# Dropout prologue and per-group ordering on the Vector engine in a residual GNN layer with layer norm (raw Bass, fp32)

A Trainium2 kernel in raw Bass, reviewed for correctness before it was run.

## The reference

~~~python
import numpy as np
import jax
import jax.numpy as jnp
def _softmax(x, axis=-1):
    return jax.nn.softmax(x, axis=axis)
def _gelu(x):
    return jax.nn.gelu(x, approximate=True)
def _silu(x):
    return jax.nn.silu(x)
def _sigmoid(x):
    return jax.nn.sigmoid(x)
def _layernorm(x, axis=-1, eps=1e-05):
    m = jnp.mean(x, axis=axis, keepdims=True)
    v = jnp.var(x, axis=axis, keepdims=True)
    return (x - m) / jnp.sqrt(v + eps)
def _scatter_add(tgt, idx, src, axis=0):
    return tgt.at[idx].add(src)
def _segment_sum(src, seg, n):
    return jax.ops.segment_sum(src, seg, n)
kernel_name = 'mk_adj_resnorm_d1_adj_r2_46d33d'
def setup_inputs(seed: int=0):
    np.random.seed(seed)
    _w = jnp.asarray
    def _rec_inputs():
        import jax
        import jax.numpy as jnp
        _gk = jax.random.key(seed)
        x = -0.000929 + 1 * jax.random.normal(jax.random.fold_in(_gk, 1), (8192, 64), jnp.float32)
        _a = jax.random.bernoulli(jax.random.fold_in(_gk, 2), 0.000488281, (8192, 8192))
        _a = jnp.logical_or(_a, jnp.swapaxes(_a, -1, -2))
        _a = jnp.logical_or(_a, jnp.eye(8192, dtype=bool))
        _af = _a.astype(jnp.float32)
        _af = _af * jax.random.uniform(jax.random.fold_in(_gk, 3), (8192, 8192), jnp.float32, 0.05, 1)
        adj = _af
        return (x, adj)
    x, adj = _rec_inputs()
    def _L0_gnn_setup():
        import jax, jax.numpy as jnp
        import numpy as np
        P_DROP = 0.1
        key = jax.random.key(seed)
        k1, k2, k3 = jax.random.split(key, 3)
        N, D = (8192, 64)
        x = jax.random.normal(k1, (N, D), dtype=jnp.float32)
        adj = jax.random.uniform(k2, (N, N), dtype=jnp.float32)
        u = jax.random.uniform(k3, (N, D), dtype=jnp.float32)
        return {'x': x, 'adj': adj, 'u': u}
    _L0_gnn_all = _L0_gnn_setup()
    _L0_gnn_in = {k: v for k, v in _L0_gnn_all.items() if k in ('u',)}
    del _L0_gnn_all
    return {'x': x, 'adj': adj, 'L0_gnn_u': _L0_gnn_in['u']}
def reference(x, adj, L0_gnn_u):
    import jax
    import jax.numpy as jnp
    def _L0_gnn_ref(x, adj, u):
        import jax, jax.numpy as jnp
        import numpy as np
        P_DROP = 0.1
        keep = (u >= P_DROP).astype(x.dtype)
        x_drop = x * keep / (1.0 - P_DROP)
        return jnp.matmul(adj, x_drop)
    x = _layernorm(x + _L0_gnn_ref(x, adj, L0_gnn_u), axis=-1)
    return x
_drawn_inputs = setup_inputs
def setup_inputs(seed=0):
    import zlib
    import numpy as np
    out = dict(_drawn_inputs(seed))
    spreads = {}
    factors = {}
    for name, (base, spread) in spreads.items():
        noise = np.random.default_rng([zlib.crc32(name.encode()), seed]).standard_normal(out[name].shape)
        drawn = base * np.exp(spread * noise) if base else spread * noise
        out[name] = jnp.asarray(drawn.astype(out[name].dtype))
    for name, factor in factors.items():
        out[name] = (out[name] * factor).astype(out[name].dtype)
    return out
~~~

## The kernel before

This version failed with a data race:

~~~text
RaceCondition: Single-core race (core 0)
WRITE(x_kept) without proper synchronization with prior op READ(x_kept) which is DVE instruction #2, but this WRITE is only synchronized with DVE instructions through #1.
Prior Instruction I-485 : DVE TensorScalarPtr wait:S[kept_ready]>=1 out=[dt.float32@x_drop_set:[[4096, 128], [1, 1024]]] in=[dt.float32@x_kept_set:[[1024, 128], [1, 1024]], 1.1111111111111112] op0=AluOpType.mult reverse0=False op1=AluOpType.bypass reverse1=False apply_transpose=False is_tensor_scalar_addr=False is_scalar_tensor_tensor=False is_tensor_tensor_scan=False negate_second_output=False  update:S[drop_ready]++1
Current Instruction I-487 : DVE TensorScalarPtr wait:S[x_loaded1]>=32 out=[dt.float32@x_kept_set:[[1024, 128], [1, 1024]]] in=[dt.float32@u_nat_set+1024:[[4096, 128], [1, 1024]], 0.1, dt.float32@x_nat_set+1024:[[4096, 128], [1, 1024]]] op0=AluOpType.is_ge reverse0=False op1=AluOpType.mult reverse1=False apply_transpose=False is_tensor_scalar_addr=False is_scalar_tensor_tensor=True is_tensor_tensor_scan=False negate_second_output=False  update:S[kept_ready]++1
~~~

~~~python
import concourse.bass as bass
from concourse import mybir
from contextlib import ExitStack
N = 8192
D = 64
P = 128
KT = N // P
CG = 1024
HALF = CG // 2
G = N // CG
R = CG // P
TC = 2
NC = KT // TC
SLOTS = 16
PIECES = 4
PT = KT // PIECES
PIECE = PT * D
P_DROP = 0.1
EPS = 1e-5
def build(nc: bass.Bass, x: bass.AP, adj: bass.AP, u: bass.AP, out: bass.AP):
    fp32 = mybir.dt.float32
    ALU = mybir.AluOpType
    ACT = mybir.ActivationFunctionType
    x_rows = x.rearrange("(p t) d -> p (t d)", p=P)
    u_rows = u.rearrange("(p t) d -> p (t d)", p=P)
    out_rows = out.rearrange("(p t) d -> p (t d)", p=P)
    with ExitStack() as ctx:
        def sb(name, shape):
            return ctx.enter_context(nc.sbuf_tensor(name, shape, fp32))
        def sem(name):
            return ctx.enter_context(nc.semaphore(name))
        adj_ring = sb("adj_ring", [P, SLOTS, TC * CG])
        x_nat = sb("x_nat", [P, KT * D])
        u_nat = sb("u_nat", [P, KT * D])
        x_kept = sb("x_kept", [P, PIECE])
        x_drop = sb("x_drop", [P, KT * D])
        identity = sb("identity", [P, P])
        acc_sb = sb("acc_sb", [P, HALF])
        summed = sb("summed", [P, R * D])
        stats = sb("stats", [P, R, 6])
        gap = sb("gap", [P, R])
        within = sb("within", [P, R])
        between = sb("between", [P, R])
        squares = sb("squares", [P, R])
        twice_mean = sb("twice_mean", [P, R])
        mean = sb("mean", [P, R])
        eps = sb("eps", [P, 1])
        std = sb("std", [P, R])
        rstd = sb("rstd", [P, R])
        normed = sb("normed", [P, R * D])
        acc = ctx.enter_context(nc.psum_tensor("acc", [P, HALF], fp32))
        back = [ctx.enter_context(nc.psum_tensor(f"back{b}", [P, HALF], fp32)) for b in range(2)]
        chunk_loaded = [sem(f"chunk_loaded{s}") for s in range(SLOTS)]
        chunk_used = sem("chunk_used")
        x_loaded = [sem(f"x_loaded{i}") for i in range(PIECES)]
        kept_ready = sem("kept_ready")
        drop_ready = sem("drop_ready")
        zeros_ready = sem("zeros_ready")
        identity_ready = sem("identity_ready")
        acc_ready = sem("acc_ready")
        acc_copied = sem("acc_copied")
        back_ready = sem("back_ready")
        sum_ready = sem("sum_ready")
        stats_ready = sem("stats_ready")
        gap_ready = sem("gap_ready")
        parts_ready = sem("parts_ready")
        between_ready = sem("between_ready")
        squares_ready = sem("squares_ready")
        eps_ready = sem("eps_ready")
        std_ready = sem("std_ready")
        rstd_ready = sem("rstd_ready")
        normed_ready = sem("normed_ready")
        out_stored = sem("out_stored")
        block = ctx.enter_context(nc.Block())
        @block.sync
        def _(sp):
            for s in range(SLOTS):
                sp.dma_start(adj_ring[:, s, :], adj[s]).then_inc(chunk_loaded[s], 16)
            with sp.Fori(1, G * NC // SLOTS) as turn:
                for s in range(SLOTS):
                    sp.wait_ge(chunk_used, (turn - 1) * SLOTS + s + 1)
                    sp.dma_start(adj_ring[:, s, :], adj[turn * SLOTS + s]).then_inc(chunk_loaded[s], 16)
        @block.gpsimd
        def _(pool):
            nc.gpsimd.memset(eps[:], EPS).then_inc(eps_ready, 1)
            nc.gpsimd.memset(identity[:], 0.0).then_inc(zeros_ready, 1)
            pool.wait_ge(zeros_ready, 1)
            nc.gpsimd.affine_select(out=identity[:], in_=identity[:], compare_op=ALU.not_equal, fill=1.0,
                                    base=0, pattern=[[-1, P]], channel_multiplier=1).then_inc(identity_ready, 1)
        @block.scalar
        def _(act):
            for i in range(PIECES):
                cols = slice(i * PIECE, (i + 1) * PIECE)
                act.dma_start(x_nat[:, cols], x_rows[:, cols]).then_inc(x_loaded[i], 16)
                act.dma_start(u_nat[:, cols], u_rows[:, cols]).then_inc(x_loaded[i], 16)
            act.wait_ge(eps_ready, 1)
            with act.Fori(0, G) as g:
                act.wait_ge(acc_ready, g + 1)
                act.wait_ge(back_ready, g * 2)
                for b in range(2):
                    cols = slice(b * HALF // 2, (b + 1) * HALF // 2)
                    nc.scalar.copy(acc_sb[:, cols], acc[:, cols]).then_inc(acc_copied, 1)
                act.wait_ge(squares_ready, g + 1)
                nc.scalar.activation(std[:], squares[:], ACT.Sqrt, scale=1.0 / D, bias=eps[:]).then_inc(std_ready, 1)
                act.wait_ge(normed_ready, g + 1)
                act.dma_start(out_rows[:, bass.ds(g * (R * D), R * D)], normed[:]).then_inc(out_stored, 16)
            act.wait_ge(out_stored, 16 * G)
        @block.tensor
        def _(pe):
            pe.wait_ge(identity_ready, 1)
            with pe.Fori(0, G) as g:
                for k in range(NC):
                    if k * TC % PT == 0:
                        pe.wait_ge(drop_ready, k * TC // PT + 1)
                    slot = k % SLOTS
                    pe.wait_ge(chunk_loaded[slot], (g * (NC // SLOTS) + k // SLOTS + 1) * 16)
                    for tt in range(TC):
                        t = k * TC + tt
                        w = x_drop[:, t * D:(t + 1) * D]
                        for h in range(2):
                            m = adj_ring[:, slot, tt * CG + h * HALF:tt * CG + (h + 1) * HALF]
                            last = nc.tensor.matmul(acc[h * D:(h + 1) * D, :], w, m,
                                                    start=(t == 0), stop=(t == KT - 1))
                    last.then_inc(chunk_used, 1)
                pe.wait_ge(chunk_used, (g + 1) * NC)
                pe.sem_inc(acc_ready, 1)
                for b in range(2):
                    pe.wait_ge(acc_copied, g * 2 + b + 1)
                    pe.wait_ge(sum_ready, g * 2)
                    for c in range(2):
                        last = nc.tensor.transpose(back[b][:, c * P:(c + 1) * P],
                                                   acc_sb[:, (b * 2 + c) * P:(b * 2 + c + 1) * P], identity[:])
                    last.then_inc(back_ready, 1)
        @block.vector
        def _(dve):
            for i in range(PIECES):
                cols = slice(i * PIECE, (i + 1) * PIECE)
                dve.wait_ge(x_loaded[i], 32)
                nc.vector.scalar_tensor_tensor(out=x_kept[:], in0=u_nat[:, cols], scalar=P_DROP,
                                               in1=x_nat[:, cols], op0=ALU.is_ge, op1=ALU.mult
                                               ).then_inc(kept_ready, 1)
                dve.wait_ge(kept_ready, i + 1)
                nc.vector.tensor_scalar(x_drop[:, cols], x_kept[:], 1.0 / (1.0 - P_DROP), None,
                                        ALU.mult).then_inc(drop_ready, 1)
            with dve.Fori(0, G) as g:
                width = R * D // 2
                for b in range(2):
                    dve.wait_ge(back_ready, g * 2 + b + 1)
                    cols = slice(b * width, (b + 1) * width)
                    nc.vector.tensor_tensor(summed[:, cols], back[b][:, 0:width],
                                            x_nat[:, bass.ds(g * (R * D) + b * width, width)],
                                            ALU.add).then_inc(sum_ready, 1)
                for r in range(R):
                    if r % (R // 2) == 0:
                        dve.wait_ge(sum_ready, g * 2 + r // (R // 2) + 1)
                    last = nc.vector.bn_stats(stats[:, r, :], summed[:, r * D:(r + 1) * D])
                last.then_inc(stats_ready, 1)
                m0, q0, m1, q1 = (stats[:, :, i] for i in (1, 2, 4, 5))
                dve.wait_ge(stats_ready, g + 1)
                nc.vector.tensor_tensor(gap[:], m0, m1, ALU.subtract).then_inc(gap_ready, 1)
                nc.vector.tensor_tensor(within[:], q0, q1, ALU.add)
                nc.vector.tensor_tensor(twice_mean[:], m0, m1, ALU.add).then_inc(parts_ready, 1)
                dve.wait_ge(gap_ready, g + 1)
                nc.vector.scalar_tensor_tensor(out=between[:], in0=gap[:], scalar=D / 4, in1=gap[:],
                                               op0=ALU.mult, op1=ALU.mult).then_inc(between_ready, 1)
                dve.wait_ge(parts_ready, g + 1)
                nc.vector.tensor_scalar(mean[:], twice_mean[:], 0.5, None, ALU.mult)
                dve.wait_ge(between_ready, g + 1)
                nc.vector.tensor_tensor(squares[:], within[:], between[:], ALU.add).then_inc(squares_ready, 1)
                dve.wait_ge(std_ready, g + 1)
                nc.vector.reciprocal(rstd[:], std[:]).then_inc(rstd_ready, 1)
                dve.wait_ge(rstd_ready, g + 1)
                dve.wait_ge(out_stored, g * 16)
                for r in range(R):
                    last = nc.vector.tensor_scalar(normed[:, r * D:(r + 1) * D], summed[:, r * D:(r + 1) * D],
                                                   mean[:, r:r + 1], rstd[:, r:r + 1],
                                                   ALU.subtract, ALU.mult)
                last.then_inc(normed_ready, 1)
def kernel(x, adj, L0_gnn_u):
    import numpy as np
    import concourse.bacc as bacc
    from concourse.bass_utils import run_bass_kernel_spmd
    x, adj, u = np.asarray(x), np.asarray(adj), np.asarray(L0_gnn_u)
    chunks = adj.reshape(P, G, R // 2, 2, P, NC, TC).transpose(1, 5, 4, 6, 3, 2, 0)
    chunks = np.ascontiguousarray(chunks).reshape(G * NC, P, TC * CG)
    arrays = {"x": x, "adj_chunks": chunks, "u": u}
    nc = bacc.Bacc("TRN2", target_bir_lowering=False, num_devices=1)
    args = [nc.dram_tensor(name, a.shape, mybir.dt.from_np(a.dtype), kind="ExternalInput").ap()
            for name, a in arrays.items()]
    out = nc.dram_tensor("out", (N, D), mybir.dt.float32, kind="ExternalOutput").ap()
    build(nc, *args, out)
    r = run_bass_kernel_spmd(nc, [arrays], core_ids=[0])
    return r.results[0]["out"]
~~~

## The change

The kernel computes layernorm(x + adj @ dropout(x)) in eight groups of 1024 output rows, streaming pre-arranged adjacency chunks through a 16-slot ring. This version drops the shared `x_kept` scratch buffer. Each quarter of the masked x is written straight into its own columns of `x_drop` and then scaled there in place. Each group on the Vector engine now starts by waiting for the previous group's `normed_ready`, so that the single-buffered work tiles can be written again.

~~~diff
--- before.py
+++ after.py
@@ -31,9 +31,8 @@
             return ctx.enter_context(nc.semaphore(name))
         adj_ring = sb("adj_ring", [P, SLOTS, TC * CG])
         x_nat = sb("x_nat", [P, KT * D])
         u_nat = sb("u_nat", [P, KT * D])
-        x_kept = sb("x_kept", [P, PIECE])
         x_drop = sb("x_drop", [P, KT * D])
         identity = sb("identity", [P, P])
         acc_sb = sb("acc_sb", [P, HALF])
         summed = sb("summed", [P, R * D])
@@ -135,16 +134,17 @@
         def _(dve):
             for i in range(PIECES):
                 cols = slice(i * PIECE, (i + 1) * PIECE)
                 dve.wait_ge(x_loaded[i], 32)
-                nc.vector.scalar_tensor_tensor(out=x_kept[:], in0=u_nat[:, cols], scalar=P_DROP,
+                nc.vector.scalar_tensor_tensor(out=x_drop[:, cols], in0=u_nat[:, cols], scalar=P_DROP,
                                                in1=x_nat[:, cols], op0=ALU.is_ge, op1=ALU.mult
                                                ).then_inc(kept_ready, 1)
                 dve.wait_ge(kept_ready, i + 1)
-                nc.vector.tensor_scalar(x_drop[:, cols], x_kept[:], 1.0 / (1.0 - P_DROP), None,
+                nc.vector.tensor_scalar(x_drop[:, cols], x_drop[:, cols], 1.0 / (1.0 - P_DROP), None,
                                         ALU.mult).then_inc(drop_ready, 1)
             with dve.Fori(0, G) as g:
                 width = R * D // 2
+                dve.wait_ge(normed_ready, g)
                 for b in range(2):
                     dve.wait_ge(back_ready, g * 2 + b + 1)
                     cols = slice(b * width, (b + 1) * width)
                     nc.vector.tensor_tensor(summed[:, cols], back[b][:, 0:width],
~~~

## The check

The check is the build for the chip, then a run in the instruction-level simulator with its race detector on. The run must end, and the outputs must be finite and agree with the reference within bounds. The ways it can end:

A. it passes
B. a data race: two accesses to the same memory (SBUF, PSUM or DRAM) that nothing orders, a PSUM bank conflict among them
C. a semaphore race: a wait that different increments can meet, or an increment or clear that is not ordered with a wait and can change what the wait sees
D. deadlock or hang: instructions wait on each other for ever, whether the build finds the cycle, the simulator stops, or the run times out
E. NaN or inf turns up in an output or on the way
F. wrong values: finite, but they differ from the reference by more than the check allows
G. a read of memory that was never written or still holds another tile's data, or an access out of bounds
H. the build refuses the kernel: no space, an operand or instruction that the hardware rules do not allow, or a check of the builder such as low-precision accumulation
I. the chip stops the program with an error

## The review, before the run

**Prologue on DVE.** The old fault was a same-engine write after read on `x_kept`. That buffer is gone and no reference to it remains. Piece i now touches only `x_drop[:, cols]`, columns 1024·i to 1024·i+1023, so pieces are disjoint. Inside a piece, `dve.wait_ge(kept_ready, i + 1)` orders the masked write before the in-place scale. The scale reads and writes an identical pattern, so the overlap is exact and elementwise. PE reads a piece only after `drop_ready` >= 1, 2, 3, 4 at k = 0, 8, 16, 24, and only the scale increments `drop_ready`.

**Work tiles reused across trips (least trusted place).** The detector demands a wait or an explicit drain even between two conflicting DVE instructions, so every single-buffered tile here needs one.
- `dve.wait_ge(normed_ready, g)` precedes the first write of trip g. The g-th increment sits on the last DVE instruction of trip g-1.
- It therefore covers earlier reads of `summed`, `stats`, `gap`, `within`, `between`, `twice_mean`, `mean` and `rstd`, and earlier writes of `normed`. At g = 0 it asks for 0.

**Within one trip.**
- `bn_stats` waits for `sum_ready` 2g+1 at r = 0 and 2g+2 at r = 4.
- The readers of `stats` wait for `stats_ready` g+1, placed on the last of eight in-order writes.
- `within` carries no increment, but `parts_ready` is on the next instruction and is awaited before `squares` is formed.
- `mean` carries none either; `rstd_ready`, from a later DVE instruction, covers it before `normed`.
- `gap`, `between` and `rstd` each have their own wait.

**Other engines.**
- `acc`: ACT reads after `acc_ready`, which PE raises only after `chunk_used` >= (g+1)·32. PE passes `acc_copied` 2g+2 before the next trip's matmuls.
- `acc_sb`: ACT rewrites it after `back_ready` >= 2g, and PE reads each half after `acc_copied`.
- `back[b]`: PE rewrites after `sum_ready` >= 2g, and DVE reads after `back_ready`. Each of the three PSUM tensors is one 2 KiB bank, so PE filling `back[1]` does not meet DVE reading `back[0]`.
- `std` and `squares`: the `squares_ready`/`std_ready` pair alternates ACT and DVE.
- `normed`: `out_stored` >= 16g before rewriting, so one store is in flight at a time.
- Ring: 256 chunks, 16 turns. SP waits for `chunk_used` (turn-1)·16+s+1, and PE waits for `chunk_loaded[slot]` (2g + k//16 + 1)·16. Both match.
- `x_loaded[i]` gets two increments of 16, and the wait asks for the full 32.

**Deadlock.** PE waits on ACT copies and earlier sums, DVE on transposes and `std`, and ACT on `squares` and `normed`. None needs an event from a later trip. The new wait is on an instruction DVE has already issued.

**PSUM accumulation.** Halves h = 0 and 1 both use `start=(t == 0)` in one bank, on partitions 0–63 and 64–127. The Trainium skill's page "PSUM — Partial Sum Buffer" says the clear covers bank × written quadrants, so the halves do not disturb each other. Two transposes into one `back` bank accumulate nothing.

**Layout.** The host transpose yields column tt·1024 + h·512 + j·128 + p for row p·64 + g·8 + 2j + h. After the transpose, `back[b]` column c·128 + h·64 + d is local row 4b+2c+h, matching `x_nat` and `out_rows`.

**Numerics.** Even and odd halves of 32 combine as q0 + q1 + 16·gap², and `D / 4` = 16. Scale 1/64 plus eps under the square root matches the reference. This takes the `bn_stats` second moment as count·variance.

**Space and uninitialised reads.** The ring takes 128 KiB, three x-sized buffers 48 KiB, and the rest about 7 KiB per partition, below 208 KiB. `eps`, `identity` and all of `acc` are written before use.

Chances: A 86%, B 5%, C 1%, D 1%, E 1%, F 3%, G 1%, H 1%, I 1%.

Forecast: A

## The result

The version passed the check.

## Why

**The prologue.** The earlier run decides this place. The detector stopped at a write of `x_kept` against its read by "DVE instruction #2" and said the write was synchronized "only … through #1". The cause is visible in the code: trip i = 1 wrote the shared buffer again, and no DVE wait asked for `drop_ready`, which the read increments.

Now each piece writes only `x_drop[:, cols]`, 1024 columns of its own, so no piece touches what an earlier piece used. Within a piece, `dve.wait_ge(kept_ready, i + 1)` orders the masked write before the scale that reads and rewrites the same columns. The Trainium skill's page "VectorE: DVE Perf Modes" states that program order alone does not make such a read safe on that engine. Dropping that wait would leave a same-engine read-after-write with nothing to order it, where the reported one was a write-after-read; not run.

PE reads piece i only after `drop_ready` reaches i + 1, and only the scale increments it. Had PE waited on `kept_ready` instead, it could have read unscaled values; not run.

**The work tiles across trips.** `dve.wait_ge(normed_ready, g)` asks at the start of trip g for all earlier trips' increments, each on the last DVE instruction of its trip. That covers the earlier uses of `summed`, `stats`, `mean` and `rstd`. The value matters: g + 1 would ask for an increment that DVE itself issues only at the end of the same trip, and DVE would wait for ever; not run.

The evidence does not show that this wait was needed. A longer chain already exists:
- ACT runs `act.wait_ge(normed_ready, g + 1)` in trip g-1, which asks for g.
- ACT then makes its trip-g copies, which raise `acc_copied`.
- PE waits for 2g + 1 of those, transposes, and raises `back_ready`.
- DVE waits for `back_ready` 2g + 1 before its first write to `summed`.

The earlier run ended in the prologue, so it says nothing about the group loop. No run shown removes only the new wait.

**Unmarked producers.** `within` and `mean` carry no increment. `parts_ready` sits on the instruction after `within`, and `rstd_ready` on one after `mean`. The tool's wording, instructions "through #1", counts DVE instructions as a prefix, so for the detector a wait on a later one includes these.

**PSUM.** `pe.sem_inc(acc_ready, 1)` would be a weak completion signal alone, but `pe.wait_ge(chunk_used, (g + 1) * NC)` precedes it, and `chunk_used` is attached to the last matmul of each chunk. The two accumulating halves share a bank but lie on partitions 0–63 and 64–127, so neither `start` clears the other's quadrants. PE passes `acc_copied` 2g + 2 before its next matmuls into `acc`.

**Ring.** Sixteen chunks are loaded ahead, then 15 turns reload the slots, 256 in all. Each reload waits for its slot's last use, and each `chunk_loaded[s]` serves one load at a time.

**Numbers.** For two halves of 32, the combining weight is 32·32/64 = 16 = `D / 4`. The pass supports reading q0 and q1 as count times variance; a plain variance would give a different `squares`. How wide the margin to the bounds was is not shown.

## On a chip

The pass does not settle how the chip's `ACT.Sqrt` rounds: the Trainium skill's page "ScalarE: Activation LUTs" gives sqrt a loose table budget and measured errors up to 58 ULP on [1,2), and nothing shown says whether the simulator reproduces that. Nothing shown gives the kernel's speed on a chip either.

## The review in hindsight

The forecast was right. The deciding step was in the prologue: "Piece i now touches only `x_drop[:, cols]`", with the `kept_ready` wait between the two instructions. That matches the reported race exactly and closes it.

The second step, finding a covering wait for every single-buffered tile, was also sound, including the two producers without an increment.

One thing was left out, though the step itself was right: the review named the cross-trip reuse as the least trusted place and rested it on `dve.wait_ge(normed_ready, g)`. It did not note that ACT's own wait on `normed_ready`, followed by `acc_copied` and `back_ready`, already ties trip g's first write of `summed` to the end of trip g-1. Following that chain would have shown two orderings there, both starting from the same `normed_ready` increment, and made the place less doubtful.

## What to carry to other kernels

In raw Bass, a scratch buffer reused by one compute engine needs its last reader ordered before the next write by a wait, direct or through a chain of other engines' waits, or by an explicit drain; the detector here flagged two DVE instructions in program order. Giving each pass its own columns removes that write-after-read, but the write-then-read inside each pass still needs its wait. When a change adds a wait on the engine's own semaphore, check that the value counts only increments already issued earlier in that engine's stream.
